# A change to a kernel

A Trainium2 kernel in raw Bass. Each change is traced through the code before it is run; then its result is given, and at the end why.

## The inputs

From the reference program:

~~~python
kernel_name = 'mk_xattn_seq_d1_seqx_r4_36b155'
~~~

The reference program's inputs, by name, type and shape:

~~~text
x: float32 [1, 2048, 256]
ctx_768: float32 [1, 1601, 192]
L0_xattn_Wq1: float32 [256, 1024]
L0_xattn_Wk1: float32 [256, 1024]
L0_xattn_Wv1: float32 [256, 1024]
L0_xattn_Wo1: float32 [1024, 256]
L0_xattn_bo1: float32 [256]
L0_xattn_Wq2: float32 [256, 1024]
L0_xattn_Wk2: float32 [192, 1024]
L0_xattn_Wv2: float32 [192, 1024]
L0_xattn_Wo2: float32 [1024, 256]
L0_xattn_bo2: float32 [256]
L0_xattn_Wp: float32 [256, 2048]
L0_xattn_bp: float32 [2048]
L0_xattn_Wf: float32 [1024, 256]
L0_xattn_bf: float32 [256]
L0_xattn_g1: float32 [256]
L0_xattn_b1: float32 [256]
L0_xattn_g2: float32 [256]
L0_xattn_b2: float32 [256]
L0_xattn_g3: float32 [256]
L0_xattn_b3: float32 [256]
~~~

## The kernel

This version passes the check below. Parts that the changes do not touch are left out, as marked.

~~~python
from contextlib import ExitStack
import concourse.bass as bass
from concourse import mybir
FP32 = mybir.dt.float32
FP32R = mybir.dt.float32r
ALU = mybir.AluOpType
ACT = mybir.ActivationFunctionType
AX = mybir.AxisListType
P = 128
HALF = P // 2
BANK = 512
TOKENS, DIM, CTX_TOKENS, CTX_DIM = 2048, 256, 1601, 192
HEADS, HEAD_DIM = 16, 64
INNER = HEADS * HEAD_DIM
FF = 1024
EPS = 1e-5
SCALE = HEAD_DIM ** -0.5
DIM_TILES = DIM // P
TOKEN_TILES = TOKENS // P
CHUNKS = TOKENS // BANK
PAIRS = HEADS // 2
UNITS = PAIRS * CHUNKS
PERIOD = 2 * CHUNKS
Q_TILES = BANK // P
MAX_TILES = 2 * Q_TILES * 4
RING = 4
CTX_TILES = -(-CTX_TOKENS // P)
CTX_LAST = CTX_TOKENS - (CTX_TILES - 1) * P
FF_TILES = FF // P
class Unit:
    def __init__(self, layer, u, i=None):
        self.layer, self.u, self.i = layer, u, i
        self.overall = layer * UNITS + u
        self.chunk = u % CHUNKS
        self.parity = u % 2
        self.pair_parity = (u // CHUNKS) % 2
        self.first = layer == 0 and u == 0
        ahead = i is not None or layer == 0
        self.has_next = ahead or u < UNITS - 1
        self.has_next_pair = ahead or u < UNITS - CHUNKS
        self.next_layer = min(layer + (u == UNITS - 1), 1)
        self.next_pair_layer = min(layer + (u >= UNITS - CHUNKS), 1)
        self.next = (u + 1) % UNITS
        self.next_pair = (u // CHUNKS + 1) % PAIRS
        self.prev_layer = layer - (u == 0)
        self.prev_pair = ((u - 1) // CHUNKS) % PAIRS
    def at(self, value, per_period):
        return value if self.i is None else self.i * per_period + value
    def norm(self, half):
        if self.i is None:
            return {(0, 30, 0): (1, 0), (0, 31, 0): (1, 1), (1, 0, 0): (1, 2), (1, 0, 1): (1, 3),
                    (1, 30, 0): (2, 0), (1, 31, 0): (2, 1), (1, 31, 1): (2, 2), (1, 32, 0): (2, 3),
                    }.get((self.layer, self.u, half))
def units(eng, layer):
    yield Unit(layer, 0)
    loops = (UNITS - 1) // PERIOD
    with eng.Fori(0, loops) as i:
        for u in range(1, PERIOD + 1):
            yield Unit(layer, u, i)
    for u in range(1 + loops * PERIOD, UNITS):
        yield Unit(layer, u)
class Attention:
    def __init__(self, layer, keys, key_chunks, max_chunks, key_rows, slots, max_steps, dve_adds):
        self.layer, self.keys = layer, keys
        self.steps = -(-keys // P)
        self.tile_keys = [min(P, keys - t * P) for t in range(self.steps)]
        self.key_chunks = key_chunks
        self.max_chunks = max_chunks
        self.key_rows = key_rows
        self.slots = slots
        self.sum_slot = [t for t, name in slots if name == "sum"][0]
        assert sum(max_steps) == MAX_TILES and len(max_steps) == self.steps
        self.max_at = [list(range(sum(max_steps[:t]), sum(max_steps[:t + 1]))) for t in range(self.steps)]
        self.dve_adds = dve_adds
        self.adds = self.steps - 1
    def jobs_at(self, unit, t):
        names = []
        for slot, name in self.slots:
            if slot == t:
                if name in ("q", "row0", "row1") and not unit.has_next:
                    continue
                if name in ("kv0", "kv1"):
                    if not unit.has_next_pair:
                        continue
                    which = 2 * (unit.chunk % 2) + int(name[2])
                    name = ("k" if unit.chunk < 2 else "v") + str(which)
                if name in ("sum", "y0", "y1") and unit.first:
                    continue
                if name[:2] == "ln" and not unit.norm(int(name[2]) // 2):
                    continue
                names.append(name)
        return names
    def added(self, unit, t):
        return unit.at(unit.u * self.adds + max(t, 1), PERIOD * self.adds)
FIRST_JOBS = ["k0", "k1", "k2", "k3", "q", "v0", "v1", "v2", "v3", "row0", "row1"]
LAST_JOBS = ["sum", "y0", "y1", "ln0", "ln1"]
class Jobs:
    def __init__(self, layers):
        order = [(0, -1, name) for name in FIRST_JOBS]
        for A in layers:
            for u in range(UNITS):
                for t in range(A.steps):
                    order += [(A.layer, u, name) for name in A.jobs_at(Unit(A.layer, u), t)]
        order += [(1, UNITS, name) for name in LAST_JOBS]
        self.numbers = {job: n for n, job in enumerate(order)}
        self.per_period = [self.numbers[l, PERIOD + 1, "q"] - self.numbers[l, 1, "q"] for l in range(2)]
        self.splits = {job: sum(1 for j in order[:n] if j[2][0] in "qk") for n, job in enumerate(order)}
    def number(self, unit, name):
        return unit.at(self.numbers[unit.layer, unit.u, name], self.per_period[unit.layer])
    def taken(self, unit, name, back=0):
        n = self.numbers[unit.layer, unit.u, name] - back
        return n % 2, unit.at(n // 2 + 1, self.per_period[unit.layer] // 2)
    def split(self, unit, name):
        return unit.at(self.splits[unit.layer, unit.u, name], PERIOD + 8)
    def last_turned(self, unit, half):
        turns = [n + 1 for job, n in self.numbers.items() if job[2] in ("ln1", "ln3")]
        number = self.numbers[unit.layer, unit.u, f"ln{2 * half}"]
        return max(n for n in turns if n <= number)
    def sums_read(self, unit):
        per_period = self.per_period[unit.layer]
        if unit.i is None:
            layer, u = (unit.layer, unit.u - 1) if unit.u > 0 else (0, UNITS - 1)
            return self.numbers[layer, u, "sum"] + 1
        if unit.u > 1:
            return unit.at(self.numbers[unit.layer, unit.u - 1, "sum"] + 1, per_period)
        return unit.at(self.numbers[unit.layer, PERIOD, "sum"] + 1 - per_period, per_period)
def wait(eng, sem, value):
    if not isinstance(value, int) or value > 0:
        eng.wait_ge(sem, value)
def xattn_block(nc, x, ctx_768, Wq1, Wk1, Wv1, Wo1, bo1, Wq2, Wk2, Wv2, Wo2, bo2, Wp, bp, Wf, bf,
                g1, b1, g2, b2, g3, b3, out):
    self_attn = Attention(
        0, TOKENS, [(BANK * j, BANK) for j in range(4)], [(BANK * j, BANK) for j in range(4)], [P, P],
        [(0, "q"), (2, "kv0"), (4, "sum"), (8, "ln0"), (8, "ln1"), (9, "y0"), (10, "y1"), (11, "row0"),
         (13, "row1"), (14, "kv1")],
        [0, 0, 2, 3, 3, 3, 3, 3, 3, 3, 3, 3, 3, 0, 0, 0], [14])
    width = -(-CTX_TOKENS // 8) * 2
    cross_attn = Attention(
        1, CTX_TOKENS, [(BANK * j, min(BANK, CTX_TOKENS - BANK * j)) for j in range(4)],
        [(min(j * (width - 2), CTX_TOKENS - width), width) for j in range(4)], [P, CTX_DIM - P],
        [(0, "q"), (2, "kv0"), (3, "sum"), (7, "ln0"), (7, "ln1"), (8, "y0"), (9, "y1"), (10, "row0"),
         (11, "row1"), (12, "kv1"), (12, "ln2"), (12, "ln3")],
        [0, 0, 2, 3, 3, 3, 4, 4, 4, 4, 4, 1, 0], [])
    assert cross_attn.max_chunks[-1][0] + width == CTX_TOKENS
    layers = [self_attn, cross_attn]
    jobs = Jobs(layers)
    x_dram = x.rearrange("b (t p) d -> p (b t) d", p=P)
    out_dram = out.rearrange("b (t p) d -> p (b t) d", p=P)
    ctx_rows = ctx_768.rearrange("b t d -> (b t) d")
    wq_dram = [w.rearrange("(c p) n -> p c n", p=P) for w in (Wq1, Wq2)]
    wo_dram = [w.rearrange("(r p) n -> p r n", p=P) for w in (Wo1, Wo2)]
    ctx = ExitStack()
    with ctx:
        def sb(name, shape, dtype=FP32, stack=ctx):
            return stack.enter_context(nc.sbuf_tensor(name, shape, dtype))
        def sem(name):
            return ctx.enter_context(nc.semaphore(name))
        x_sb = sb("x_sb", [P, TOKEN_TILES, DIM])
        xn_t = sb("xn_t", [P, DIM_TILES, TOKENS])
        ctx_t = sb("ctx_t", [P, 2, CTX_TOKENS])
        q_hi = [[sb(f"q_hi{b}{a}", [P, BANK], FP32R) for a in range(2)] for b in range(2)]
        q_lo = [[sb(f"q_lo{b}{a}", [HALF + 1, BANK], FP32R) for a in range(2)] for b in range(2)]
        v_sb = sb("v_sb", [P, 2, TOKEN_TILES, P])
        probs = sb("probs", [P, RING, 2, BANK])
        sums = sb("sums", [P, 2, 2, BANK])
        w_q = [[sb(f"w_q{l}{b}", [P, DIM_TILES, P]) for b in range(2)] for l in range(2)]
        w_k = [[sb(f"w_k{l}{b}", [P, DIM_TILES, P]) for b in range(2)] for l in range(2)]
        w_v = [[sb(f"w_v{l}{b}", [P, DIM_TILES, P]) for b in range(2)] for l in range(2)]
        w_o = [[sb(f"w_o{l}{b}", [P, DIM]) for b in range(2)] for l in range(2)]
        o_raw = sb("o_raw", [P, 2, BANK])
        o_norm = sb("o_norm", [P, BANK])
        sum_recip = sb("sum_recip", [P, BANK])
        part_max = sb("part_max", [P, 2 * Q_TILES, 4])
        query_max = sb("query_max", [P, 2 * Q_TILES])
        max_rows = [sb(f"max_rows{a}", [Q_TILES, P], FP32R) for a in range(2)]
        ident = sb("ident", [P, P])
        ones = sb("ones", [P, P])
        one_row = sb("one_row", [1, BANK])
        eps_col = sb("eps_col", [P, 1])
        gains = sb("gains", [P, 3, DIM_TILES])
        shifts = sb("shifts", [P, 3, DIM_TILES])
        bias_b = sb("bias_b", [P, 3, DIM])
        bp_sb = sb("bp_sb", [P, 2 * FF_TILES])
        norm_stage = sb("norm_stage", [P, Q_TILES, DIM])
        stats = sb("stats", [P, TOKEN_TILES, 6])
        moments = sb("moments", [P, TOKEN_TILES, 2])
        std = sb("std", [P, TOKEN_TILES])
        rstd = sb("rstd", [P, TOKEN_TILES])
        attn_memory = ExitStack()
        k_hi_lo, k_hi_one = [], []
        for b in range(2):
            k_hi_lo.append([sb(f"k_hi_lo{b}{a}", [P, TOKENS], FP32R, attn_memory) for a in range(2)])
            k_hi_one.append([sb(f"k_hi_one{b}{a}", [HALF + 1, TOKENS], FP32R, attn_memory) for a in range(2)])
        attn_memory.close()
        w_p = sb("w_p", [P, DIM_TILES, 2 * FF])
        w_f = sb("w_f", [P, FF_TILES, DIM])
        gelu_sb = sb("gelu_sb", [P, 4, BANK])
        hidden = sb("hidden", [P, FF_TILES, BANK])
        xn_stage = probs[:, :, :, :].rearrange("p r a n -> p (r a n)").rearrange("p (t d) -> p t d", d=DIM)
        ctx_stage = v_sb[:, :, :, :].rearrange("p b t n -> p (b t n)")[:, 0:CTX_TILES * CTX_DIM].rearrange(
            "p (t d) -> p t d", d=CTX_DIM)
        def bank(name):
            return ctx.enter_context(nc.psum_tensor(name, [P, BANK], FP32))
        score_banks = [bank(f"scores{n}") for n in range(2)]
        max_banks = [bank(f"max_scores{n}") for n in range(3)]
        out_bank = bank("attn_out")
        work_banks = [bank(f"work{n}") for n in range(2)]
        four_banks = work_banks + score_banks
        ff_banks = max_banks + [out_bank]
        x_loaded = [sem(f"x_loaded{g}") for g in range(4)]
        ctx_loaded = sem("ctx_loaded")
        vec_loaded = sem("vec_loaded")
        ff_loaded = sem("ff_loaded")
        qkv_loaded = [[sem(f"qkv_loaded{l}{b}") for b in range(2)] for l in range(2)]
        wo_loaded = [[sem(f"wo_loaded{l}{b}") for b in range(2)] for l in range(2)]
        consts_set = sem("consts_set")
        ident_zeroed = sem("ident_zeroed")
        ident_ready = sem("ident_ready")
# ... lines 219 to 251 left out
        QKV_DMAS = [3, 5]
        def job_bank(unit, name):
            number = jobs.numbers[unit.layer, unit.u, name]
            return four_banks[number % 4] if unit.u < 0 and name[0] != "r" else work_banks[number % 2]
        def wait_taken(eng, unit, name, back=0):
            parity, value = jobs.taken(unit, name, back)
            wait(eng, work_taken[parity], value)
        def taken(unit, name):
            return work_taken[jobs.taken(unit, name)[0]]
        block = ctx.enter_context(nc.Block())
        @block.sync
        def _(sp):
            def load_qkv(l, b, cols):
                s = qkv_loaded[l][b]
                sp.dma_start(w_q[l][b][:, :, :], wq_dram[l][:, :, cols]).then_inc(s, 16)
                for w, dram in ((w_k, (Wk1, Wk2)[l]), (w_v, (Wv1, Wv2)[l])):
                    if l == 0:
                        sp.dma_start(w[l][b][:, :, :],
                                     dram.rearrange("(c p) n -> p c n", p=P)[:, :, cols]).then_inc(s, 16)
                    else:
                        for c, rows in enumerate(cross_attn.key_rows):
                            sp.dma_start(w[l][b][0:rows, c, :], dram[c * P:c * P + rows, cols]).then_inc(s, 16)
            for g in range(4):
# ... lines 275 to 292 left out
            def attention(l, A):
                def job(unit, name):
                    nxt = unit.next
                    if name == "q":
                        sp.wait_ge(hi_ready, jobs.split(unit, name) + 1)
                        for a in range(2):
                            q = q_hi[nxt % 2][a]
                            sp.dma_start(q[HALF:P, :].bitcast(FP32), q[0:HALF, :].bitcast(FP32)).then_inc(queries_doubled, 16)
                    elif name[0] == "k":
                        sp.wait_ge(hi_ready, jobs.split(unit, name) + 1)
                        start, width = layers[unit.next_pair_layer].key_chunks[int(name[1])]
                        b = unit.next_pair % 2
                        for a in range(2):
                            sp.dma_start(k_hi_one[b][a][0:HALF, start:start + width].bitcast(FP32),
                                         k_hi_lo[b][a][0:HALF, start:start + width].bitcast(FP32)).then_inc(keys_doubled, 16)
                    elif name[:3] == "row":
                        a = int(name[3])
                        wait_taken(sp, unit, name)
                        for i in range(Q_TILES):
                            sp.dma_start(q_lo[nxt % 2][a][HALF:HALF + 1, i * P:(i + 1) * P].bitcast(FP32),
                                         max_rows[a][i:i + 1, :].bitcast(FP32)).then_inc(rows_placed[a], 16)
                if l == 0:
                    for name in FIRST_JOBS:
                        job(Unit(0, -1), name)
                for unit in units(sp, l):
                    if l == 1 and unit.u == UNITS - CHUNKS:
                        sp.wait_ge(scores_ready[1], 2 * unit.u * A.steps)
                        sp.dma_start(w_p[:, :, :], Wp.rearrange("(c p) n -> p c n", p=P)).then_inc(ff_loaded, 16)
                        sp.dma_start(w_f[:, :, :], Wf.rearrange("(f p) n -> p f n", p=P)).then_inc(ff_loaded, 16)
                    for t in range(A.steps):
                        for name in A.jobs_at(unit, t):
                            job(unit, name)
                            if name == "q" and unit.chunk == 2 and unit.u // CHUNKS + 2 < PAIRS:
                                sp.wait_ge(work_ready, jobs.number(unit, "q") + 1)
                                b = unit.pair_parity
                                load_qkv(l, b, bass.ds(unit.at((unit.u // CHUNKS + 2) * P, 2 * P), P))
                            if name == "y1" and unit.chunk == 0 and CHUNKS <= unit.u < UNITS - CHUNKS:
                                sp.wait_ge(work_ready, jobs.number(unit, "y1") + 1)
                                pair = unit.u // CHUNKS + 1
                                sp.dma_start(w_o[l][pair % 2][:, :], wo_dram[l][:, bass.ds(unit.at(pair, 2), 1), :]
# ... lines 333 to 340 left out
        def _(pool):
# ... lines 342 to 345 left out
            def attention(l, A):
                for unit in units(pool, l):
                    for s in range(1, A.steps):
                        if s in A.dve_adds:
                            continue
                        rows = A.tile_keys[s]
                        acc = sums[0:rows, unit.parity, :, :]
                        first = probs[0:rows, unit.u * A.steps % RING, :, :] if s == 1 else acc
                        if s == 1 and not unit.first:
                            pool.wait_ge(work_ready, jobs.sums_read(unit))
                        if s > 1:
                            pool.wait_ge(sums_added[l], A.added(unit, s - 1))
                        pool.wait_ge(probs_ready[l], unit.at(2 * (unit.u * A.steps + s) + 2, 2 * PERIOD * A.steps))
                        nc.gpsimd.tensor_tensor(acc, first, probs[0:rows, (unit.u * A.steps + s) % RING, :, :],
                                                ALU.add).then_inc(sums_added[l], 1)
            attention(0, self_attn)
            attention(1, cross_attn)
        @block.tensor
        def _(pe):
            def first_norm():
                pe.wait_ge(ident_ready, 1)
                for g in range(4):
                    for c in range(DIM_TILES):
                        k = 2 * g + c
                        wait(pe, xn_ready, k - 3)
                        for j in range(4):
                            pe.wait_ge(normalised, 4 * g + j + 1)
                            last = nc.tensor.transpose(four_banks[k % 4][:, j * P:(j + 1) * P],
                                                       xn_stage[:, 4 * g + j, c * P:(c + 1) * P], ident[:, :])
                        last.then_inc(xn_turned, 1)
            def turn_context():
                pe.wait_ge(ctx_loaded, 32)
                for g in range(4):
                    for c, rows in enumerate(cross_attn.key_rows):
                        k = 2 * g + c
                        pe.wait_ge(xn_ready, 8)
# ... lines 382 to 388 left out
            def attention(l, A):
                def scores(unit, t):
                    m = A.tile_keys[t]
                    cols = slice(t * P, t * P + m)
                    for a in range(2):
                        k_both, k_one = k_hi_lo[unit.pair_parity][a], k_hi_one[unit.pair_parity][a]
                        dst = score_banks[a][0:m, :]
                        if l == 1 and unit.u == 0 and t == 0:
                            pe.wait_ge(probs_ready[0], 2 * (UNITS * self_attn.steps - 1) + a + 1)
                        elif not (unit.first and t == 0):
                            pe.wait_ge(probs_ready[l], unit.at(2 * (unit.u * A.steps + t - 1) + a + 1,
                                                               2 * PERIOD * A.steps))
                        nc.tensor.matmul(dst, k_both[:, cols], q_hi[unit.parity][a][:, :], start=True, stop=False)
                        if t == 0:
                            pe.wait_ge(rows_placed[a], unit.at(64 * (unit.overall + 1), 64 * PERIOD))
                            if unit.chunk == 0 and a == 0:
                                pe.wait_ge(keys_doubled, unit.at(128 * (unit.overall // CHUNKS + 1), 256))
                        nc.tensor.matmul(dst, k_one[:, cols], q_lo[unit.parity][a][:, :],
                                         start=False, stop=True).then_inc(scores_ready[l], 1)
                        yield
                def weighted_values(unit, t):
                    m = A.tile_keys[t]
                    slot = (unit.u * A.steps + t) % RING
                    pe.wait_ge(probs_ready[l], unit.at(2 * (unit.u * A.steps + t) + 2, 2 * PERIOD * A.steps))
                    if t == 0 and not unit.first:
                        pe.wait_ge(out_copied, unit.at(unit.overall, PERIOD))
                        if unit.chunk == 0:
                            before = Unit(l, unit.u - 1, unit.i) if unit.u > 0 else Unit(0, UNITS - 1)
                            wait_taken(pe, before, "v3")
                    for a in range(2):
                        last = nc.tensor.matmul(out_bank[a * HALF:(a + 1) * HALF, :],
                                                v_sb[0:m, unit.pair_parity, t, a * HALF:(a + 1) * HALF],
                                                probs[0:m, slot, a, :], start=(t == 0), stop=(t == A.steps - 1))
                    last.then_inc(values_used[l], 1)
                def max_tile(unit, n):
                    nxt = unit.next
                    a, i, kc = n // 16, n // 4 % 4, n % 4
                    start, width = layers[unit.next_layer].max_chunks[kc]
                    dst = max_banks[n % 3][:, 0:width]
                    last_in_bank = n - 3 if n > 2 else MAX_TILES - 1 - (MAX_TILES - 1 - n) % 3 - MAX_TILES
                    if not (unit.u == -1 and n < 3):
                        pe.wait_ge(max_tile_taken, unit.at(MAX_TILES * (unit.overall + 1) + last_in_bank + 1, PERIOD * MAX_TILES))
                    if n == 0:
# ... lines 432 to 436 left out
                def job(unit, name):
                    work = job_bank(unit, name)
                    wait_taken(pe, unit, name, 4 if unit.u < 0 and name[0] in "kq" else 2)
                    nxt, pair = unit.next, unit.next_pair
                    B = layers[unit.next_pair_layer]
                    src = (xn_t, ctx_t)[B.layer]
# ... lines 443 to 448 left out
                    elif name[0] == "k":
                        if name == "k0":
                            pe.wait_ge(qkv_loaded[B.layer][pair % 2],
                                       unit.at(16 * QKV_DMAS[B.layer] * (pair // 2 + 1), 16 * QKV_DMAS[B.layer]))
                        start, width = B.key_chunks[int(name[1])]
                        for c, rows in enumerate(B.key_rows):
                            last = nc.tensor.matmul(work[:, 0:width], w_k[B.layer][pair % 2][0:rows, c, :],
                                                    src[0:rows, c, start:start + width],
                                                    start=(c == 0), stop=(c == DIM_TILES - 1))
                    elif name[0] == "v":
                        for t in range(4 * int(name[1]), min(4 * int(name[1]) + 4, B.steps)):
                            m = B.tile_keys[t]
                            for c, rows in enumerate(B.key_rows):
                                last = nc.tensor.matmul(work[0:m, (t % 4) * P:(t % 4 + 1) * P],
                                                        src[0:rows, c, t * P:t * P + m],
                                                        w_v[B.layer][pair % 2][0:rows, c, :],
                                                        start=(c == 0), stop=(c == DIM_TILES - 1))
                    elif name == "sum":
                        if unit.prev_layer == l:
                            pe.wait_ge(sums_added[l], unit.at(unit.u * A.adds, PERIOD * A.adds))
                        else:
                            pe.wait_ge(sums_added[0], UNITS * self_attn.adds)
                        prev = (unit.u - 1) % 2
# ... lines 472 to 474 left out
                    elif name[0] == "y":
                        prev_pair = unit.prev_pair
                        if name == "y0":
                            pe.wait_ge(out_normed, unit.at(unit.overall, PERIOD))
                            if (unit.u - 1) % CHUNKS == 0:
# ... lines 480 to 484 left out
                    elif name[:2] == "ln":
                        norm, chunk = unit.norm(int(name[2]) // 2)
                        c = int(name[2]) % 2
                        pe.wait_ge(normalised, TOKEN_TILES * norm + 4 * chunk + 4)
                        for j in range(Q_TILES):
                            last = nc.tensor.transpose(work[:, j * P:(j + 1) * P],
                                                       norm_stage[:, j, c * P:(c + 1) * P], ident[:, :])
                    else:
                        a = int(name[3])
                        pe.wait_ge(head_max_ready, unit.at(2 * (unit.overall + 1) + a + 1, 2 * PERIOD))
# ... lines 495 to 497 left out
                if l == 0:
# ... lines 499 to 503 left out
                    for name in ("k0", "k1", "k2", "k3", "q", "v0", "v1", "v2", "v3"):
                        job(before, name)
                    for n in range(MAX_TILES):
                        max_tile(before, n)
                    job(before, "row0")
                    job(before, "row1")
                for unit in units(pe, l):
                    for t in range(A.steps):
                        tiles = list(A.max_at[t]) if unit.has_next else []
                        for _ in scores(unit, t):
                            if tiles and tiles[0] > 0:
                                max_tile(unit, tiles.pop(0))
                        for name in A.jobs_at(unit, t):
                            job(unit, name)
                        if t > 0:
                            weighted_values(unit, t - 1)
# ... lines 520 to 523 left out
                weighted_values(unit, A.steps - 1)
                return job
            first_norm()
            turn_context()
            attention(0, self_attn)
            job = attention(1, cross_attn)
            after = Unit(1, UNITS)
            job(after, "sum")
            pe.wait_ge(ff_loaded, 32)
            pe.wait_ge(max_tile_taken, 2 * UNITS * MAX_TILES)
            pe.wait_ge(probs_ready[1], 2 * UNITS * cross_attn.steps)
            pe.wait_ge(out_copied, 2 * UNITS)
            def feed_forward(q):
                for f in range(FF_TILES):
                    for name in {2: ("y0", "y1"), 5: ("ln0", "ln1")}.get(f, ()) if isinstance(q, int) else ():
                        job(after, name)
                    gate, up = ff_banks[2 * (f % 2)], ff_banks[2 * (f % 2) + 1]
                    wait(pe, hidden_done, q * FF_TILES + (f - 1))
# ... lines 542 to 557 left out
            feed_forward(0)
            for name in ("ln0", "ln1"):
                wait_taken(pe, after, name)
            with pe.Fori(1, CHUNKS) as q:
                feed_forward(q)
        @block.scalar
        def _(act):
            def std_of(n, g):
                act.wait_ge(moments_done, TOKEN_TILES * n + 4 * g + 4)
                nc.scalar.activation(std[:, 4 * g:4 * g + 4], moments[:, 4 * g:4 * g + 4, 1], ACT.Sqrt,
                                     bias=eps_col[:, :]).then_inc(std_done, 1)
            def take_norm(n, g, c, bank, done):
                nc.scalar.activation(xn_t[:, c, g * BANK:(g + 1) * BANK], bank[:, :], ACT.Identity,
                                     bias=shifts[:, n, c:c + 1], scale=gains[:, n, c:c + 1]).then_inc(done, 1)
            def first_norm():
                act.wait_ge(consts_set, 1)
                for g in range(4):
                    std_of(0, g)
                act.wait_ge(vec_loaded, 160)
                for g in range(4):
                    for c in range(DIM_TILES):
                        k = 2 * g + c
                        act.wait_ge(xn_turned, k + 1)
                        take_norm(0, g, c, four_banks[k % 4], xn_ready)
            def take_context():
                for g in range(4):
                    for c, rows in enumerate(cross_attn.key_rows):
                        k = 2 * g + c
                        width = min(BANK, CTX_TOKENS - g * BANK)
                        act.wait_ge(ctx_turned, k + 1)
                        nc.scalar.copy(ctx_t[0:rows, c, g * BANK:g * BANK + width],
                                       four_banks[k % 4][0:rows, 0:width]).then_inc(ctx_ready, 1)
            def attention(l, A):
                def exp(unit, t):
                    m = A.tile_keys[t]
                    slot = (unit.u * A.steps + t) % RING
                    for a in range(2):
                        act.wait_ge(scores_ready[l], unit.at(2 * (unit.u * A.steps + t) + a + 1,
                                                             2 * PERIOD * A.steps))
                        if a == 0 and not (unit.first and t < RING):
# ... lines 598 to 600 left out
                            else:
                                B = layers[unit.prev_layer]
# ... lines 603 to 606 left out
                        src = score_banks[a][0:m, :]
                        nc.scalar.activation(probs[0:m, slot, a, :], src, ACT.Exp,
                                             scale=SCALE).then_inc(probs_ready[l], 1)
                def job(unit, name):
                    if name[0] not in "qkvrl":
                        return
                    act.wait_ge(work_ready, jobs.number(unit, name) + 1)
                    work = job_bank(unit, name)
                    nxt, pair_parity = unit.next, unit.next_pair % 2
                    B = layers[unit.next_pair_layer]
                    if name == "q":
                        for a in range(2):
                            src = work[a * HALF:(a + 1) * HALF, :]
                            last = nc.scalar.copy(q_hi[nxt % 2][a][0:HALF, :], src)
                        last.then_inc(hi_ready, 1)
                    elif name[0] == "k":
                        start, width = B.key_chunks[int(name[1])]
                        for a in range(2):
                            src = work[a * HALF:(a + 1) * HALF, 0:width]
                            last = nc.scalar.copy(k_hi_lo[pair_parity][a][0:HALF, start:start + width], src)
                        last.then_inc(hi_ready, 1)
                    elif name[0] == "v":
                        t0 = 4 * int(name[1])
                        tiles = min(4, B.steps - t0)
                        m = B.tile_keys[t0]
                        nc.scalar.copy(v_sb[0:m, pair_parity, t0:t0 + tiles, :],
                                       work[0:m, 0:tiles * P].rearrange("p (t n) -> p t n", n=P)
                                       ).then_inc(taken(unit, name), 1)
                    elif name[:2] == "ln":
                        norm, chunk = unit.norm(int(name[2]) // 2)
                        take_norm(norm, chunk, int(name[2]) % 2, work, taken(unit, name))
                    else:
                        nc.scalar.mul(max_rows[int(name[3])][:, :], work[0:Q_TILES, 0:P],
                                      -1.0).then_inc(taken(unit, name), 1)
                def copy_out(unit):
                    if unit.prev_layer == l:
                        act.wait_ge(values_used[l], unit.at(unit.u * A.steps, PERIOD * A.steps))
                    else:
                        act.wait_ge(values_used[0], UNITS * self_attn.steps)
                    nc.scalar.copy(o_raw[:, (unit.u - 1) % 2, :], out_bank[:, :]).then_inc(out_copied, 1)
                if l == 0:
                    for name in FIRST_JOBS:
                        job(Unit(0, -1), name)
                for unit in units(act, l):
                    for t in range(A.steps):
                        exp(unit, t)
                        for half, step in enumerate((1, A.steps - 2)):
                            if t == step and unit.norm(half):
                                std_of(*unit.norm(half))
                        for name in A.jobs_at(unit, t):
                            job(unit, name)
                        if t == 0 and not unit.first:
                            copy_out(unit)
                return job, copy_out
            first_norm()
            take_context()
# ... lines 663 to 668 left out
            attention(0, self_attn)
            job, copy_out = attention(1, cross_attn)
            after = Unit(1, UNITS)
            copy_out(after)
            def gelu(q):
                for f in range(FF_TILES):
                    if isinstance(q, int) and f == 3:
                        std_of(*after.norm(0))
                    if isinstance(q, int) and f == 5:
                        job(after, "ln0")
                        job(after, "ln1")
                    wait(act, gate_ready, q * FF_TILES + (f + 1))
                    wait(act, hidden_done, q * FF_TILES + (f - 1))
                    nc.scalar.activation(gelu_sb[:, f % 2, :], ff_banks[2 * (f % 2)][:, :], ACT.Gelu,
                                         bias=bp_sb[:, FF_TILES + f:FF_TILES + f + 1]).then_inc(gelu_done, 1)
# ... lines 684 to 687 left out
        def _(dve):
# ... lines 689 to 691 left out
            def token_stats(n, g):
                for t in range(4 * g, 4 * g + 4):
                    nc.vector.bn_stats(stats[:, t, :], x_sb[:, t, :]).then_inc(stats_done, 1)
                for t in range(4 * g, 4 * g + 4):
                    dve.wait_ge(stats_done, TOKEN_TILES * n + t + 1)
                    nc.vector.bn_aggr(moments[:, t, :], stats[:, t, :]).then_inc(moments_done, 1)
            def normalise(n, g, stage):
                dve.wait_ge(std_done, 4 * n + g + 1)
                nc.vector.reciprocal(rstd[:, 4 * g:4 * g + 4], std[:, 4 * g:4 * g + 4]).then_inc(rstd_done, 1)
                dve.wait_ge(rstd_done, 4 * n + g + 1)
                for j in range(4):
                    t = 4 * g + j
                    nc.vector.tensor_scalar(stage[:, j, :], x_sb[:, t, :], moments[:, t, 0:1],
                                            rstd[:, t:t + 1], ALU.subtract, ALU.mult).then_inc(normalised, 1)
            def add_bias(n, g):
                dve.wait_ge(normalised, TOKEN_TILES * n + 4 * g + 4)
                rows = x_sb[:, 4 * g:4 * g + 4, :]
                nc.vector.tensor_tensor(rows, rows, bias_b[:, n:n + 1, :].to_broadcast([P, 4, DIM]),
                                        ALU.add).then_inc(bias_added, 1)
            def first_norm():
                for g in range(4):
                    dve.wait_ge(x_loaded[g], 16)
                    token_stats(0, g)
                for g in range(4):
                    normalise(0, g, xn_stage[:, 4 * g:4 * g + 4, :])
                dve.wait_ge(vec_loaded, 160)
                for g in range(4):
                    add_bias(0, g)
            def later_stats(unit, half):
                n, g = unit.norm(half)
                from_unit = unit if half == 1 or unit.u == UNITS else Unit(*((unit.layer, unit.u - 1) if unit.u > 0
                                                                             else (0, UNITS - 1)))
                wait_taken(dve, from_unit, "y1")
                token_stats(n, g)
            def later_norm(unit, half):
                n, g = unit.norm(half)
                if (n, g) != (1, 0):
                    dve.wait_ge(work_ready, jobs.last_turned(unit, half))
                normalise(n, g, norm_stage)
                add_bias(n, g)
            def attention(l, A):
                def take_max(unit, n):
                    nxt = unit.overall + 1
                    a, j, kc = n // 16, n // 4, n % 4
                    width = layers[unit.next_layer].max_chunks[kc][1]
                    dve.wait_ge(max_tile_ready, unit.at(MAX_TILES * nxt + n + 1, PERIOD * MAX_TILES))
                    nc.vector.tensor_reduce(part_max[:, j, kc:kc + 1], max_banks[n % 3][:, 0:width], AX.X,
                                            ALU.max).then_inc(max_tile_taken, 1)
                    if n % 16 == 15:
                        dve.wait_ge(max_tile_taken, unit.at(MAX_TILES * nxt + n + 1, PERIOD * MAX_TILES))
                        heads = slice(a * Q_TILES, (a + 1) * Q_TILES)
                        nc.vector.tensor_reduce(query_max[:, heads], part_max[:, heads, :], AX.X,
                                                ALU.max).then_inc(head_max_ready, 1)
                def add_probs(unit, s):
                    rows = A.tile_keys[s]
                    acc = sums[0:rows, unit.parity, :, :]
                    dve.wait_ge(probs_ready[l], unit.at(2 * (unit.u * A.steps + s) + 2, 2 * PERIOD * A.steps))
                    dve.wait_ge(sums_added[l], A.added(unit, s - 1))
                    nc.vector.tensor_tensor(acc, acc, probs[0:rows, (unit.u * A.steps + s) % RING, :, :],
                                            ALU.add).then_inc(sums_added[l], 1)
                def job(unit, name):
                    nxt = unit.next
                    work = job_bank(unit, name)
                    if name[0] in "qk":
                        pair_parity = unit.next_pair % 2
                        dve.wait_ge(hi_ready, jobs.split(unit, name) + 1)
                        for a in range(2):
                            if name == "q":
                                hi = q_hi[nxt % 2][a][0:HALF, :]
                                lo, width = q_lo[nxt % 2][a][0:HALF, :], BANK
                            else:
                                start, width = layers[unit.next_pair_layer].key_chunks[int(name[1])]
                                both = k_hi_lo[pair_parity][a]
                                hi, lo = both[0:HALF, start:start + width], both[HALF:P, start:start + width]
                            last = nc.vector.tensor_tensor(lo, work[a * HALF:(a + 1) * HALF, 0:width],
                                                           hi.bitcast(FP32), ALU.subtract)
                        last.then_inc(taken(unit, name), 1)
                    elif name == "sum":
                        dve.wait_ge(work_ready, jobs.number(unit, name) + 1)
                        for part in range(4):
                            cols = slice(part * P, (part + 1) * P)
                            last = nc.vector.reciprocal(sum_recip[:, cols], work[:, cols])
                            if part < 3:
                                yield
                        last.then_inc(taken(unit, name), 1)
                        wait_taken(dve, unit, name)
                        dve.wait_ge(out_copied, unit.at(unit.overall, PERIOD))
                        nc.vector.tensor_tensor(o_norm[:, :], o_raw[:, (unit.u - 1) % 2, :], sum_recip[:, :],
                                                ALU.mult).then_inc(out_normed, 1)
                    elif name[0] == "y":
                        t = 4 * ((unit.u - 1) % CHUNKS) + 2 * int(name[1])
                        rows = x_sb[:, t:t + 2, :]
                        dve.wait_ge(work_ready, jobs.number(unit, name) + 1)
                        nc.vector.tensor_tensor(rows, rows, work[:, :].rearrange("p (t d) -> p t d", d=DIM),
                                                ALU.add).then_inc(taken(unit, name), 1)
                def finish(parts):
                    for _ in parts:
                        pass
                if l == 0:
                    before = Unit(0, -1)
                    for name in ("k0", "k1", "k2", "k3", "q"):
                        finish(job(before, name))
                    for n in range(MAX_TILES):
                        take_max(before, n)
                late_job = None
                for unit in units(dve, l):
                    if unit.u == 1:
                        dve.wait_ge(bias_added, 4 * l + 4)
                    for t in range(A.steps):
                        tiles = list(A.max_at[t]) if unit.has_next else []
                        for half, step in enumerate((1, A.steps - 2)):
                            if unit.norm(half) and t == step:
                                later_stats(unit, half)
                                if half == 0:
                                    later_norm(unit, half)
                            if unit.norm(half) and half == 1 and t == step + 1:
                                later_norm(unit, half)
                        if late_job:
                            finish(late_job)
                            late_job = None
                        for n in tiles:
                            take_max(unit, n)
                        for name in A.jobs_at(unit, t):
                            if name[0] == "k" and t < A.steps - 1:
                                late_job = job(unit, name)
                                continue
                            pending = job(unit, name)
                            next(pending, None)
                            if name == "sum":
                                recips = pending
                        if A.sum_slot < t < A.sum_slot + 4 and not unit.first:
                            next(recips, None)
                        if t - 1 in A.dve_adds:
                            add_probs(unit, t - 1)
                return job
            first_norm()
            attention(0, self_attn)
            job = attention(1, cross_attn)
            after = Unit(1, UNITS)
            for _ in job(after, "sum"):
                pass
            def feed_forward(q):
                for f in range(FF_TILES):
                    if isinstance(q, int) and f == 2:
                        for name in ("y0", "y1"):
                            list(job(after, name))
                        later_stats(after, 0)
                    if isinstance(q, int) and f == 3:
                        later_norm(after, 0)
                    dve.wait_ge(up_ready, q * FF_TILES + (f + 1))
                    dve.wait_ge(gelu_done, q * FF_TILES + (f + 1))
                    wait(dve, down_ready, q * 2)
                    nc.vector.scalar_tensor_tensor(hidden[:, f, :], ff_banks[2 * (f % 2) + 1][:, :],
                                                   bp_sb[:, f:f + 1], gelu_sb[:, f % 2, :], ALU.add,
                                                   ALU.mult).then_inc(hidden_done, 1)
                for j in range(2):
                    dve.wait_ge(down_ready, q * 2 + (j + 1))
                    if isinstance(q, int):
                        dve.wait_ge(bias_added, 12)
                    rows = x_sb[:, bass.ds(q * 4 + 2 * j, 2), :]
                    nc.vector.tensor_tensor(rows, rows, score_banks[j][:, :].rearrange("p (t d) -> p t d", d=DIM),
                                            ALU.add).then_inc(result_ready, 1)
            feed_forward(0)
            with dve.Fori(1, CHUNKS) as q:
                feed_forward(q)
_PREFIX = "L0_xattn_"
_NAMES = ["Wq1", "Wk1", "Wv1", "Wo1", "bo1", "Wq2", "Wk2", "Wv2", "Wo2", "bo2", "Wp", "bp", "Wf", "bf",
          "g1", "b1", "g2", "b2", "g3", "b3"]
_INS = ["x", "ctx_768"] + [_PREFIX + n for n in _NAMES]
def kernel(**inputs):
    import numpy as _np
    import concourse.bacc as _bacc
    from concourse import mybir as _mybir
    from concourse.bass_utils import run_bass_kernel_spmd as _run
    nc = _bacc.Bacc("TRN2", target_bir_lowering=False, num_devices=1)
    arrays, args = {}, []
    for name in _INS:
        a = _np.ascontiguousarray(inputs[name])
        arrays[f"in_{name}_dram"] = a
        args.append(nc.dram_tensor(f"in_{name}_dram", a.shape, _mybir.dt.from_np(a.dtype), kind="ExternalInput").ap())
    out = nc.dram_tensor("out_dram", (1, TOKENS, DIM), _mybir.dt.float32, kind="ExternalOutput").ap()
    xattn_block(nc, *args, out)
    r = _run(nc, [arrays], core_ids=[0])
    return r.results[0]["out_dram"]
~~~

## The check

Each version is built for the chip and then run in the instruction-level simulator with its race detector on. The run must end, and the outputs must be finite and agree with the reference within bounds. A version can fail by a data race, a semaphore race, a deadlock, NaN or inf, wrong values, a read of memory that it has not written, or a refusal by the build. The simulator fills memory that was never written with NaN and refuses most reads of bytes that still belong to an earlier tile. The race detector takes semaphore waits and drains, with what follows from them, as order. Queue order serves between TensorE's matmuls and transposes, except in the row-tile case below; on another engine it does not order a compute instruction's write after an earlier compute instruction's read, whatever the distance. It also counts as data races, when nothing orders them, two engines on one PSUM bank and 32-partition quadrant, reads included; two matmuls from different row tiles of one tiling mode into one bank and quadrant; and two Pool instructions in which different Q7 cores both read or both write the same 16 partitions, the cores being counted from each operand's start partition. A wait on an engine's compute instruction covers its earlier compute instructions. Most reads of SBUF or PSUM bytes last written under another tensor's name are refused, padding included.

## Change 1, to the kernel above

~~~diff
--- before.py
+++ after.py
@@ -60,7 +60,8 @@
     for u in range(1 + loops * PERIOD, UNITS):
         yield Unit(layer, u)
 class Attention:
-    def __init__(self, layer, keys, key_chunks, max_chunks, key_rows, slots, max_steps, dve_adds):
+    def __init__(self, layer, keys, key_chunks, max_chunks, key_rows, slots, recip_steps, max_steps, dve_adds,
+                 norm_slots=None, norm_recip_steps=None):
         self.layer, self.keys = layer, keys
         self.steps = -(-keys // P)
         self.tile_keys = [min(P, keys - t * P) for t in range(self.steps)]
@@ -68,14 +69,15 @@
         self.max_chunks = max_chunks
         self.key_rows = key_rows
         self.slots = slots
-        self.sum_slot = [t for t, name in slots if name == "sum"][0]
+        self.recip_steps = recip_steps
+        self.norm_slots, self.norm_recip_steps = norm_slots or slots, norm_recip_steps or recip_steps
         assert sum(max_steps) == MAX_TILES and len(max_steps) == self.steps
         self.max_at = [list(range(sum(max_steps[:t]), sum(max_steps[:t + 1]))) for t in range(self.steps)]
         self.dve_adds = dve_adds
         self.adds = self.steps - 1
     def jobs_at(self, unit, t):
         names = []
-        for slot, name in self.slots:
+        for slot, name in self.norm_slots if unit.norm(1) else self.slots:
             if slot == t:
                 if name in ("q", "row0", "row1") and not unit.has_next:
                     continue
@@ -90,6 +92,9 @@
                     continue
                 names.append(name)
         return names
+    def recips_at(self, unit, t):
+        steps = self.norm_recip_steps if unit.norm(1) else self.recip_steps
+        return 0 if unit.first else steps.count(t)
     def added(self, unit, t):
         return unit.at(unit.u * self.adds + max(t, 1), PERIOD * self.adds)
 FIRST_JOBS = ["k0", "k1", "k2", "k3", "q", "v0", "v1", "v2", "v3", "row0", "row1"]
@@ -133,14 +138,19 @@
         0, TOKENS, [(BANK * j, BANK) for j in range(4)], [(BANK * j, BANK) for j in range(4)], [P, P],
         [(0, "q"), (2, "kv0"), (4, "sum"), (8, "ln0"), (8, "ln1"), (9, "y0"), (10, "y1"), (11, "row0"),
          (13, "row1"), (14, "kv1")],
+        [5, 6, 7, 8],
         [0, 0, 2, 3, 3, 3, 3, 3, 3, 3, 3, 3, 3, 0, 0, 0], [14])
     width = -(-CTX_TOKENS // 8) * 2
     cross_attn = Attention(
         1, CTX_TOKENS, [(BANK * j, min(BANK, CTX_TOKENS - BANK * j)) for j in range(4)],
         [(min(j * (width - 2), CTX_TOKENS - width), width) for j in range(4)], [P, CTX_DIM - P],
+        [(0, "q"), (1, "kv0"), (2, "kv1"), (7, "ln0"), (7, "ln1"), (8, "row0"), (9, "sum"), (11, "row1"),
+         (12, "y0"), (12, "y1")],
+        [10, 11, 11, 12],
+        [0, 0, 3, 4, 4, 4, 4, 4, 4, 4, 1, 0, 0], [],
         [(0, "q"), (2, "kv0"), (3, "sum"), (7, "ln0"), (7, "ln1"), (8, "y0"), (9, "y1"), (10, "row0"),
          (11, "row1"), (12, "kv1"), (12, "ln2"), (12, "ln3")],
-        [0, 0, 2, 3, 3, 3, 4, 4, 4, 4, 4, 1, 0], [])
+        [4, 5, 6, 7])
     assert cross_attn.max_chunks[-1][0] + width == CTX_TOKENS
     layers = [self_attn, cross_attn]
     jobs = Jobs(layers)
@@ -811,16 +821,16 @@
                             late_job = None
                         for n in tiles:
                             take_max(unit, n)
+                        for _ in range(A.recips_at(unit, t)):
+                            next(recips, None)
                         for name in A.jobs_at(unit, t):
                             if name[0] == "k" and t < A.steps - 1:
                                 late_job = job(unit, name)
                                 continue
-                            pending = job(unit, name)
-                            next(pending, None)
                             if name == "sum":
-                                recips = pending
-                        if A.sum_slot < t < A.sum_slot + 4 and not unit.first:
-                            next(recips, None)
+                                recips = job(unit, name)
+                            else:
+                                finish(job(unit, name))
                         if t - 1 in A.dve_adds:
                             add_probs(unit, t - 1)
                 return job
~~~

### Trace

**Step 1, the diff in order.**
- `Attention.__init__`: new `recip_steps`, and optional `norm_slots` and `norm_recip_steps`. `sum_slot` is removed.
- `jobs_at`: units with `unit.norm(1)` take `norm_slots`. This touches job numbering, `work_ready`, both `work_taken` semaphores and the work banks.
- `recips_at`: how many pieces of the `sum` reciprocal VectorE runs at a step, 0 for the first unit.
- `self_attn`: same slots, pieces at steps [5, 6, 7, 8].
- `cross_attn`: the default slots move `kv0`/`kv1` to 1/2, `sum` to 9 and `y0`/`y1` to 12, with pieces at [10, 11, 11, 12] and new `max_steps`. The old slots become `norm_slots`, with pieces at [4, 5, 6, 7].
- VectorE loop: `sum` only creates the generator. Pieces run after `take_max` of the step and before its jobs. Other jobs are finished at once.

**Step 2, does the generator still finish?** It has three `yield`s after pieces 0, 1 and 2. The fourth `next` runs piece 3, `last.then_inc(taken(unit, name), 1)`, the wait on it and the multiply into `o_norm`. Every list has four entries, and each entry lies after its `sum` slot (4, 9 or 3). All four pieces run, and `recips` exists before its first use because the generator is created in an earlier step. `y0` comes at 9, 12 or 8, on or after the last piece. In cross step 12 the piece precedes the `y0` job. No lost part here.

**Step 3, when does the work bank of `sum` come free in self attention?** Before the change, piece 0 ran at step 4 and pieces 1 to 3 at steps 5, 6 and 7. So the increment of `work_taken` was queued before anything of step 8. Now piece 3 stands in step 8, behind
`for n in tiles: take_max(unit, n)`.
The new neighbours ahead of it are the maxima of step 8.

`max_steps` for self is [0,0,2,3,3,3,3,3,3,...]. Step 2 has tiles 0-1, step 3 has 2-4, step 4 has 5-7, step 5 has 8-10, step 6 has 11-13, step 7 has 14-16 and step 8 has 17, 18 and 19.

**Step 4, an ordinary self unit, for example u = 5.** There is no `ln`, so the next jobs after `sum` are `y0` (9), `y1` (10) and `row0` (11). TensorE calls `wait_taken(pe, unit, name, 2)`, so `y1` at step 10 waits for `sum` taken. By then TensorE has issued all tiles of steps 8 and 9, so VectorE passes `take_max` of step 8 and runs piece 3. `y0` waits `out_normed`, which the same fourth piece gives. TensorE at step 9 has already issued every tile of step 8, so this also resolves. Units 1 to 29 run.

**Step 5, self unit 30.** `norm(0)` is (1, 0), so `ln0` and `ln1` appear at slot 8. The unit has chunk 2, so its order is q, v0, sum, ln0, ln1, y0, and so on.
- `ln0` with back 2 waits for v0, which ScalarE takes at step 2. That is satisfied.
- `ln1` with back 2 has number(`sum`) as its n. It waits `work_taken[n % 2] >= n // 2 + 1`. Each job gives one increment to its parity, so this value needs the increment of `sum` itself, that is, piece 3.

Where does TensorE stand relative to tiles 17 to 19? `scores` yields once per head, twice in all, and each yield lets `tiles.pop(0)` issue one tile: 17 and 18. Then come
`for name in A.jobs_at(unit, t): job(unit, name)`
and `weighted_values(unit, t - 1)`. Tile 19 remains in the local list. Lines 520 to 523 are left out, but they stand after the jobs and `weighted_values`. The printed part of the loop has no other call that could issue the remainder. `tiles` is rebuilt each step, and VectorE consumes all 32 tiles, so tile 19 can only follow `ln1` in TensorE's queue.

**Step 6, do the two waits close a cycle?** VectorE at step 8 of unit 30 runs `take_max(unit, 19)`, which waits `max_tile_ready >= 32*31 + 19 + 1 = 1012`. The increment line itself is in the omitted part of `max_tile`. The waits count one per tile, so 1011 is reached with tile 18. Count 1012 needs tile 19, which is behind `ln1` on TensorE. `ln1` waits for piece 3 of `sum`, which VectorE issues only after `take_max(unit, 19)`. Matmuls start in program order on TensorE and the VectorE queue is strict FIFO, so neither can overtake. A wait on either queue also holds what follows it.

**Step 7, could something else satisfy one side?** Other incrementers of `work_taken` are later jobs (`ln0`, other parity; `y0` and on, behind `ln1`) and earlier ones already counted in n // 2 + 1. `max_tile_ready` comes from max tiles only. Nothing releases it. In the old order, `sum` was fully reciprocated at step 7, before `take_max(17)`. The old arrangement therefore had no such edge, which agrees with the passing kernel.

**Step 8, does the run reach unit 30?** `ln0` waits for `normalised`, which comes from `later_norm` at step 1. TensorE's `sum` at step 4 waits `sums_added` of unit 29, which GpSimd and VectorE have given. VectorE pieces 0 to 2 at steps 5 to 7 wait only for `work_ready` of `sum`, issued at step 4. Tiles 5 to 16 flow, since their steps hold no job that waits for piece 3. Nothing stops it earlier.

**Step 9, remaining places.** Cross unit 0 uses `norm_slots`: `sum` 3, `ln0`/`ln1` 7, last piece 7, and four max tiles at step 7. Two of these are issued after the jobs, so the same cycle appears there. For ordinary cross units, `row1` at 11 follows `sum` and `row0`, and is number `sum` + 1. `y0` at 12 waits for `sum` taken. Step 12 has no max tiles, so its last piece is free.

`sums_read` for u = 1 in the first loop trip gives end of unit 0 minus 3. Unit 0 has its `sum` earlier than that, so the wait is late rather than early.

Moving `kv0` to step 1 writes K halves of the other pair parity. Their last score reads belong to an earlier unit, and ScalarE has waited `scores_ready` for later scores by then. `late_job` set at 1 is finished at 2 before the next is set.

**Step 10, weighing.** No earlier race or wrong value was found in self units 0 to 29. The forecast is a hang at self unit 30, step 8: TensorE in `ln1` on `work_taken`, VectorE in `take_max(19)` on `max_tile_ready`. It depends only on program order, so it should come on every schedule.

Verdict before the run: it deadlocks (chance of passing: 4 in 100).

### Result

The version deadlocked.

~~~text
DeadlockException: Deadlock detected!
simulate(): machine quiescent with 9 timeline(s) still parked — deadlock:
  Core 0: PE waits for ACT, ACT waits for PE.
  The program has branches, so an instruction said to be still to come may never run.
  Core 0: PE is stuck at I-7531 (EventSemaphore, just before kernel.py:500): work_taken0 (Sem139) is 125 and must be >= 126. ACT I-15442 (Activation, kernel.py:580) would add 1, but ACT is stuck at it; 74 more instructions would add to it.
  Core 0: ACT is stuck at I-15442 (Activation, kernel.py:580): work_ready (Sem138) is 252 and must be >= 253. PE I-7535 (Matmult, kernel.py:500) would add 1, but comes 4 instructions after I-7531, where PE is stuck; 147 more instructions would add to it.
  Core 0: SP is stuck at I-468 (DMACopy, kernel.py:322): work_taken1 (Sem140) is 126 and must be >= 128. ACT I-15462 (Activation, kernel.py:649) would add 1, but comes 10 instructions after I-15442, where ACT is stuck; 73 more instructions would add to it.
  Core 0: DVE is stuck at I-20222 (TensorReduce, kernel.py:748): max_tile_ready (Sem135) is 1011 and must be >= 1012. PE I-7540 (Matmult, kernel.py:444) would add 1, but comes 7 instructions after I-7531, where PE is stuck; 524 more instructions would add to it.
  Core 0: PL is stuck at I-1964 (TensorTensor, kernel.py:369): probs_r
~~~

## Trying a fix

Steps 5 and 6 found it: `work_taken0` 125 of 126 lacks `sum`'s increment from VectorE, not that of the ACT instruction named; DVE's 1011 of 1012 is tile 19. The PL line is cut. Piece 3 must precede the `ln` step's maxima; step 9's cross list needs this too.

~~~diff
--- before.py
+++ after.py
@@ -139,5 +139,5 @@
         [(0, "q"), (2, "kv0"), (4, "sum"), (8, "ln0"), (8, "ln1"), (9, "y0"), (10, "y1"), (11, "row0"),
          (13, "row1"), (14, "kv1")],
-        [5, 6, 7, 8],
+        [5, 6, 7, 7],
         [0, 0, 2, 3, 3, 3, 3, 3, 3, 3, 3, 3, 3, 0, 0, 0], [14])
     width = -(-CTX_TOKENS // 8) * 2
@@ -151,5 +151,5 @@
         [(0, "q"), (2, "kv0"), (3, "sum"), (7, "ln0"), (7, "ln1"), (8, "y0"), (9, "y1"), (10, "row0"),
          (11, "row1"), (12, "kv1"), (12, "ln2"), (12, "ln3")],
-        [4, 5, 6, 7])
+        [4, 5, 6, 6])
     assert cross_attn.max_chunks[-1][0] + width == CTX_TOKENS
     layers = [self_attn, cross_attn]
~~~

Piece 3 now follows the maxima of self step 7 or cross norm step 6, where TensorE has no job, so `ln1` finds its bank free. Four pieces remain, all after `sum`. The new risk is a fault hidden behind unit 30: the default cross order has never run. There `row0` needs tile 15 from step 6, `row1` tile 31 from step 10, and `y0` a piece without maxima at step 12; these hold, so a pass is likely. Chance of passing: 87 in 100.

The patched version passed the check.

The run confirms that the deadlock is gone and that no second fault appears on the default cross order; a chip run was not made. The patch cures the fault. It gives up the fourth piece's later step: two pieces now share self step 7, or step 6 of the cross norm list. The cross hunk was not tested alone. "Piece 3 must precede the `ln` step's maxima" is too strong: preceding tile 19, or tile 21 in cross unit 0, is enough. Nor need `ln1` find its bank free: it may still wait for piece 3, which no longer stands behind a tile issued after `ln1`.

## Why change 1 failed

The rule comes from the code's waits plus the Trainium skill's pages on TensorE and PSUM: matmuls keep program order and VectorE's queue is strict FIFO. A wait must therefore not stand ahead of the work that the other engine needs before it can satisfy that wait. Before the change, the last piece ran a step before `ln0` and `ln1`, in both layers. A chip would hang too (not run).

The trace in hindsight. The forecast was right. Steps 5 and 6 decided it, and they hold.

Step 5 inferred that the left-out lines after `weighted_values` issue the remaining tile, and step 6 did not see the increment in `max_tile`. The patch rests on the first as well. The message supports both: I-7540, which adds to `max_tile_ready`, comes 7 after I-7531. The second place, cross unit 0 in step 9, follows from the code, but the failing run stopped before it; the patched version ends those pieces at step 6 and does not have it. In step 1, "Other jobs are finished at once" is wrong for the `k` jobs before the last step, which `late_job` puts off to the next step, as step 9 uses; the forecast does not rest on it.

To carry over. When work that releases a buffer is moved to a later step, check which waits now stand ahead of it on its in-order queue, and whether the instructions they need are issued by the other engine only after it waits for that release. Do this also for the rare units with extra jobs, where "two jobs back" names a different job.
